# A change to a kernel

A Trainium2 kernel in raw Bass. Each change is traced through the code before it is run; then its result is given, and at the end why.

## The inputs

From the reference program:

~~~python
kernel_name = 'mk_perceiver_d2_seqx_r8_e2c65c'
~~~

The reference program's inputs, by name, type and shape:

~~~text
x: float32 [4, 128, 128]
ctx_1024: float32 [4, 2048, 128]
L0_xattn_Wq: float32 [128, 128]
L0_xattn_bq: float32 [128]
L0_xattn_Wk: float32 [128, 128]
L0_xattn_bk: float32 [128]
L0_xattn_Wv: float32 [128, 128]
L0_xattn_bv: float32 [128]
L0_xattn_Wo: float32 [128, 128]
L0_xattn_bo: float32 [128]
L0_attn_W_in: float32 [128, 512]
L0_attn_conv_w: float32 [256, 1, 4]
L0_attn_conv_b: float32 [256]
L0_attn_W_x: float32 [256, 40]
L0_attn_W_dt: float32 [8, 256]
L0_attn_b_dt: float32 [256]
L0_attn_A_log: float32 [256, 16]
L0_attn_D: float32 [256]
L0_attn_W_out: float32 [256, 128]
L0_ffn_w_gate: float32 [512, 128]
L0_ffn_w_up: float32 [512, 128]
L0_ffn_w_down: float32 [128, 512]
L1_xattn_Wg: float32 [128, 128]
L1_xattn_bg: float32 [128]
L1_xattn_Wo: float32 [128, 128]
L1_xattn_bo: float32 [128]
L1_attn_w_qkv: float32 [384, 128]
L1_attn_w_proj: float32 [128, 128]
L1_attn_b_proj: float32 [128]
L1_attn_rel_bias_table: float32 [32, 16]
L1_ffn_W1: float32 [512, 128]
L1_ffn_b1: float32 [512]
L1_ffn_W2: float32 [128, 512]
L1_ffn_b2: float32 [128]
~~~

## The kernel

This version passes the check below. Parts that the changes do not touch are left out, as marked.

~~~python
from contextlib import ExitStack
import concourse.bass as bass
from concourse import mybir
ALU = mybir.AluOpType
ACT = mybir.ActivationFunctionType
F32 = mybir.dt.float32
BF16 = mybir.dt.bfloat16
AX = mybir.AxisListType.X
P = 128
NB = 4
D = 128
T = NB * P
# ... lines 13 to 21 left out
INNER = 512
# ... lines 23 to 34 left out
COLS = [("bq", 1), ("bk", 1), ("bv", 1), ("head_mask", HG), ("conv_b", DH), ("b_dt", DH), ("d_skip", DH),
        ("a_log", DH * NS), ("b1", IC), ("bg", 1), ("one_hot", BC), ("woT", D)]
# ... lines 37 to 48 left out
FIRST = {"heads": {7: 0, 11: 1, 14: 2}, "inverse": {7: 0, 11: 1, 15: 2, 18: 3}, "scale": {7: 0, 11: 1, 15: 2, 19: 3},
         "project": {7: 0, 11: 1, 17: 2}, "add": {8: 0, 12: 1, 16: 2, 20: 3}, "moments": {8: 0, 14: 1, 16: 2, 20: 3},
         "rstd": {8: 0, 17: 1, 19: 2, 20: 3}, "norm": {9: 0, 15: 1, 19: 2, 21: 3}, "turned": {17: 0, 18: 1, 19: 2, 21: 3}}
LATER = {"heads": VALUES, "inverse": VALUES, "scale": SCALE, "project": PROJECT, "add": ADD, "moments": ADD, "rstd": RSTD,
# ... lines 53 to 67 left out
SSM_GROUPS = [(0, 2, [(1, 0), (1, 2 * P)], (0, 0)), (2, 3, [(2, 0), (2, P)], (7, 2 * P)),
# ... lines 69 to 75 left out
def two_layers(nc, early, cols, late, rows, ctx_T, taps, ctx, out):
    st = ExitStack()
    with st:
        def sb(name, shape, dt=F32):
            return st.enter_context(nc.sbuf_tensor(name, shape, dt))
# ... lines 81 to 103 left out
        X = [E("x").rearrange("p (b d) -> p b d", b=NB)]
# ... lines 105 to 144 left out
            return flat.rearrange(f"p ({' '.join(names)}) -> p {' '.join(names)}", **dict(zip(names, shape)))
        decay = turn("ssm", [NDA, T])
        wz = turn("heads", [HG, NG, HG, HD], at=used["ssm"])
        u = turn("ssm", [DH, T])
        gate = turn("ssm", [DH, T])
        bc_parts = sb("bc_parts", [3 * BC, T], BF16)
        delta = turn("ssm", [DH, T])
        du = turn("ssm", [DH, T])
        a_neg = sb("a_neg", [P, DH, NS])
        loop_at = used["ssm"]
        w_tap = turn("ssm", [CONV, DH * P])
        xn_pad = turn("ssm", [NB, CONV - 1 + P])
        used["ssm"] = loop_at + 4 * T
        sp = turn("ssm", [DH, 3, T])
        bc_rest = turn("ssm", [T])
        dt_low = turn("ssm", [T])
        bc_f32 = dt_low[0:BC, :]
        state = turn("ssm", [3, T], at=loop_at)
        read = turn("ssm", [3, T])
        skip = turn("skip", [DH, P], at=loop_at + 12 * T)
        y2 = turn("ssm", [DH, T])
        du_T = turn("ssm", [NB, DH, P])
        du_B = turn("ssm", [2, NB, DH, P])
        c_region = turn("ssm", [3, T])
        b_tok = sb("b_tok", [P, NB, NS])
        c_own = sb("c_own", [P, 2, T])
        c_dram = nc.dram_tensor("c_scratch", (NS, T), F32)
        w_red = sb("w_red", [P, 5])
        w_scale = sb("w_scale", [P, 5])
        w_inv = sb("w_inv", [P, 5])
        w_tmp = sb("w_tmp", [P, INNER])
        w_abs = w_tmp
        q_heads = turn("heads", [HG, T], at=8960)
        probs_T = turn("heads", [2 * NG, HG, P])
        w_names = ["w_gateT", "w_upT", "w_downT", "w1T", "w2T"]
        wq = [sb(f"wq_{n}", [P, INNER], BF16) for n in w_names]
        w_pair = sb("w_pair", [2, 1])
        w_diag = sb("w_diag", [2, 2])
        q_abs = sb("q_abs", [P, NB])
        q_step = sb("q_step", [P, NB])
        q_inv = sb("q_inv", [P, NB])
        q_mul = sb("q_mul", [P, NB])
        q_gate = sb("q_gate", [P, NB])
        q_up = sb("q_up", [P, NB])
        q_rnd = turn("swiglu", [NB, D])
        xq = sb("xq", [P, NB, D], BF16)
        xq_T = sb("xq_T", [P, T], BF16)
        sw = turn("swiglu", [NB, INNER])
        hid = turn("swiglu_rest", [NB, INNER], at=8960)
        h_abs = sb("h_abs", [P, NB])
        h_step = sb("h_step", [P, NB])
        h_inv = sb("h_inv", [P, NB])
        h_mul = sb("h_mul", [P, NB])
        h_out = sb("h_out", [P, NB])
        h_rnd = turn("swiglu_rest", [NB, INNER])
        hq = turn("swiglu_rest", [NB, INNER], BF16)
        hq_T = turn("swiglu_rest", [NB, IC, P], BF16)
        neg_biased = turn("self", [3, HG, P])
# ... lines 203 to 209 stand in the diff
        inv = sb("inv", [P, NB])
        p2 = turn("gated", [2, 4, 512])
        p2_T = turn("gated", [4, 4, P])
        mix_T = turn("gated", [2, P])
        g_T = turn("gated", [T])
        rel_bias = turn("gated", [NH, P])
        ext = sb("ext", [P, 2, 2, IC])
        ext_row = sb("ext_row", [2 * IC, 2])
        ident_255 = sb("ident_255", [2 * IC, 2 * IC])
        neg_round = sb("neg_round", [P, 1])
        rng = sb("rng", [P, 2, 2])
        zs = sb("zs", [P, 2, 8])
        t1 = turn("mlp", [T])
        t2 = turn("mlp", [T])
        h_T = turn("mlp", [IC, T])
        h_r1 = turn("mlp", [IC, T])
        h_r2 = turn("mlp", [IC, T])
        h_q = turn("mlp", [IC, T], BF16)
        bank = [st.enter_context(nc.psum_tensor(f"bank{i}", [P, 512], F32)) for i in range(8)]
        def spread_bank(n):
            return BY_B.index(n) % 2 * 2
        def c_rows(n):
            if n < 2:
                return c_own[:, n, :]
            if n < 5:
                return c_region[:, n - 2, :]
            if n < 8:
                return (xn_T[:, :], k_T[:, :], xb[:, :, :].rearrange("p b d -> p (b d)"))[n - 5]
            if n < 12:
                return diff[:, n - 8].rearrange("p h k -> p (h k)")
            return X[n - 9].rearrange("p b d -> p (b d)")
        def c_full(n):
            n0, n1 = C_GROUPS[c_group(n)]
            return 16 * (n1 - n0)
        def c_group(n):
            return next(i for i, (n0, n1) in enumerate(C_GROUPS) if n0 <= n < n1)
        def drives_before(k):
            return k - DH * sum(n < k // DH for n in BY_PE)
        def step_bank(w):
            return bank[(FIRST_BANKS + LATER_BANKS)[w]]
        def late_proj(b):
            return bank[b - 1][:, 0:P]
        def turned_xn(n, b):
            if n == 2 and b >= 2:
                return bank[7][:, 3 * P:4 * P]
            at = bank[[7, 6, 5 + b % 2, 7 if b == 3 else b][n]]
            return at[:, b * P:b * P + P]
        def turned_hq(b):
            return bank[5 + b % 2][:, 0:256].bitcast(BF16)
        def down_at(b):
            return (bank[0][:, 0:D], bank[7][:, 0:D], bank[7][:, 3 * P:4 * P], bank[6][:, 3 * P:4 * P])[b]
        def queries_at(b):
            return (bank[7][:, P:2 * P], bank[4][:, P:2 * P], bank[7][:, P:2 * P], bank[7][:, 2 * P:3 * P])[b]
        def turned_xq(b):
            return bank[0 if b % 2 else 7][:, 0:P // 2].bitcast(BF16)
        def kv_bank(v, r):
            return bank[4 if v == 0 and r == 1 else 6]
# ... lines 267 to 273 left out
        names = """taps_in early_in cols_in cols_rest_in k_bias v_bias_ps v_bias late_in rows_in bias_out bias_in stored consts ones_set eps_set act_step dve_step
            pool_step w_red w_abs w_pair w_diag w_all w_scaled w_quant bias_vec bias_sb ln_mv ln_rstd xn xnT xnT_sb x_ready
# ... lines 276 to 278 left out
            decay drive drive_pe b_tok_ps b_tok duT duT_sb du_B state read y y2 out_ps q_mul q_rnd h_mul h_rnd xq q_gate xqT xqT_sb gate_ps up_ps silu
            hid hq hqT hqT_sb down g_ps g_sb g_scores c_gate_ps c_gate row_max shift p2 p2T p2T_sb mix mix_sb
            fin ext ext_ps ext_row rng z_inv z_out xnT_all xq8 hid_ps hid_sb h_round h_clip h_q h_q_last down8""".split()
        S = {n: sem("s_" + n) for n in names}
# ... lines 283 to 286 left out
        def done(ins, name):
            return ins.then_inc(S[name], 1)
        block = st.enter_context(nc.Block())
        @block.sync
        def _(sp_):
# ... lines 292 to 294 left out
            sp_.dma_start(cols_sb[:, 0:small], cols[:, 0:small]).then_inc(S["cols_in"], 16)
            sp_.dma_start(ctx_T_sb[:, 0, NC // 2:NC, :], ctx_T[0][:, NC // 2:NC, :]).then_inc(ctx_T_rest_in, 16)
            for b in range(1, NB):
                sp_.dma_start(ctx_T_sb[:, b, :, :], ctx_T[b]).then_inc(ctx_T_in[b], 16)
                if b == 1:
                    sp_.dma_start(cols_sb[:, small:], cols[:, small:]).then_inc(S["cols_rest_in"], 16)
# ... lines 301 to 324 left out
        def _(pool):
            steps = [0]
            def link(ins):
                done(ins, "pool_step")
                steps[0] += 1
                pool.wait_ge(S["pool_step"], steps[0])
            done(pool.memset(ones[:, :], 1.0), "ones_set")
            link(pool.memset(wz[:, :, :, :, :].rearrange("p j g k d -> p (j g k d)"), 0.0))
            done(pool.memset(v_heads[:, :, :, :, :, :].rearrange("p b j g k d -> p (b j g k d)"), 0.0), "pads")
            link(pool.memset(ones_heads[:, :, :, :].rearrange("p j k d -> p (j k d)"), 0.0))
# ... lines 335 to 343 left out
            def add_bias(i, name):
# ... lines 345 to 349 left out
                done(pool.tensor_tensor(xb[:, :, :], X[i], row(name)[:, None, :].to_broadcast([P, NB, D]), ALU.add),
# ... lines 351 to 353 left out
            link(pool.tensor_tensor(own_half[:, :], masks[:, :, 0], masks[:, :, 1], ALU.add))
# ... lines 355 to 361 left out
            def quantise_weight(i):
# ... lines 363 to 365 left out
                link(pool.tensor_scalar(w_tmp[:, :], L(w_names[i]), w_inv[:, i:i + 1], ROUND, ALU.mult, ALU.add))
                link(pool.tensor_scalar(w_tmp[:, :], w_tmp[:, :], ROUND + top_q, ROUND - top_q, ALU.min, ALU.max))
                done(pool.tensor_scalar(wq[i][:, :], w_tmp[:, :], -ROUND, 1.0, ALU.add, ALU.mult), "w_quant")
# ... lines 369 to 377 left out
            done(pool.tensor_tensor(delta[:, 1, :], du[:, 1, :], sp[:, 1, 1, :], ALU.add), "delta_rest")
# ... lines 379 to 387 left out
                done(pool.tensor_tensor(read[:, k % 3, :], state[:, k % 3, :], c_rows(n), ALU.mult), "read")
            for b in (2, 3):
                pool.wait_ge(S["xn"], 2 * NB + 2)
                pool.wait_ge(S["ln_rstd"], 2 * NB + b + 1)
                done(pool.tensor_scalar(xn[:, b, :], X[2][:, b, :], mv[:, b, 0:1], rstd[:, b:b + 1],
                                        ALU.subtract, ALU.mult), "xn")
            for b in (2, 3):
                pool.wait_ge(S["q_mul"], 2)
                link(pool.tensor_scalar(q_rnd[:, b, :], xn[:, b, :], q_mul[:, b:b + 1], ROUND, ALU.mult, ALU.add))
                done(pool.tensor_scalar(xq[:, b, :], q_rnd[:, b, :], -ROUND, None, ALU.add), "xq")
            for b in (2, 3):
                pool.wait_ge(S["h_mul"], 2)
                link(pool.tensor_scalar(h_rnd[:, b, :], hid[:, b, :], h_mul[:, b:b + 1], ROUND, ALU.mult, ALU.add))
                done(pool.tensor_scalar(hq[:, b, :], h_rnd[:, b, :], -ROUND, None, ALU.add), "hq")
# ... lines 402 to 406 left out
            for t in range(1, 4 * NB):
# ... lines 408 to 410 left out
                done(pool.tensor_tensor(diff[:, w % 4], neg_biased[:, t % 3],
                                        neg_max[:, w % 4, :, None].to_broadcast([P, HG, P]), ALU.subtract), "diff")
            add_bias(5, "b2")
        @block.scalar
        def _(act):
            steps = [0]
            def link(ins):
                done(ins, "act_step")
                steps[0] += 1
                act.wait_ge(S["act_step"], steps[0])
            def rsqrt_var(i, b):
                act.wait_ge(S["ln_mv"], NB * i + b + 1)
                link(act.activation(lnv[:, b:b + 1], mv[:, b, 1:2], ACT.Ln, bias=eps_col[:, :]))
                done(act.activation(rstd[:, b:b + 1], lnv[:, b:b + 1], ACT.Exp, scale=-0.5), "ln_rstd")
            def copy_xn_T(n, b):
# ... lines 426 to 429 left out
                done(act.activation(dst, turned_xn(n, b), ACT.Copy), "xnT_sb")
# ... lines 431 to 435 left out
            def channel_inputs(i):
                b0, b1, conv_at, _ = SSM_GROUPS[i]
                n = (b1 - b0) * P
                for hf in range(DH):
# ... lines 440 to 442 left out
                    done(act.activation(u[:, hf, b0 * P:b1 * P], bank[at][:, col:col + n], ACT.Silu,
                                        bias=C("conv_b", hf)), "u")
            def gates(i):
                b0, b1, _, (gate_bank, at) = SSM_GROUPS[i]
                n = (b1 - b0) * P
                act.wait_ge(S["gates_ps"], i + 1)
                done(act.activation(gate[:, :, b0 * P:b1 * P],
# ... lines 450 to 511 left out
            link(act.activation(a_rates, C("a_log", 0, DH * NS), ACT.Exp))
# ... lines 513 to 528 left out
            for hf in range(DH):
                act.wait_ge(S["sp_abs"], hf + 1)
                link(act.activation(sp[:, hf, 2, :], sp[:, hf, 0, :], ACT.Exp, scale=-1.0))
# ... lines 532 to 590 left out
            def copy_g(b):
                act.wait_ge(S["g_ps"], b + 1)
                done(act.activation(g_T[:, b * P:b * P + P], queries_at(b), ACT.Copy), "g_sb")
# ... lines 594 to 605 left out
            for b in range(NB):
                act.wait_ge(S["shift"], b + 1)
                for g in range(4):
# ... lines 609 to 612 left out
                    done(act.activation(p2[:, b % 2, g, :], bank[g][:, :], ACT.Exp, bias=shift[:, b:b + 1],
# ... lines 614 to 641 left out
            for c in range(IC):
                act.wait_ge(S["hid_ps"], c + 1)
                done(act.activation(h_T[:, c, :], bank[c][:, :], ACT.Gelu, scale=zs[:, 0, 5:6],
                                    bias=C("b1", c)), "hid_sb")
# ... lines 646 to 655 left out
        def _(dve):
            steps = [0]
            def link(ins):
                done(ins, "dve_step")
                steps[0] += 1
                dve.wait_ge(S["dve_step"], steps[0])
# ... lines 662 to 667 left out
            def moments(i, b):
                if i:
                    dve.wait_ge(S["x_ready"], NB * (i - 1) + b + 1)
                link(dve.bn_stats(stats[:, b, :], X[i][:, b, :]))
                done(dve.bn_aggr(mv[:, b, :], stats[:, b, :]), "ln_mv")
            def normed(i, b):
                dve.wait_ge(S["ln_rstd"], NB * i + b + 1)
                done(dve.tensor_scalar(xn[:, b, :], X[i][:, b, :], mv[:, b, 0:1], rstd[:, b:b + 1],
                                       ALU.subtract, ALU.mult), "xn")
# ... lines 677 to 681 left out
            def keys_values(v):
# ... lines 683 to 685 left out
                for r in range(2):
# ... lines 687 to 689 left out
                    ins = dve.tensor_tensor(own_values(v, half * r, half), turned[:, slot:slot + half], bias, ALU.add)
                done(ins, "v_sb")
            def reduce_weight(i):
                dve.wait_ge(S["late_in"], 16)
                done(dve.tensor_reduce(w_red[:, i:i + 1], L(w_names[i]), AX, ALU.max, apply_absolute_value=True), "w_red")
            def weight_sums():
                dve.wait_ge(S["bias_vec"], 1)
                done(dve.tensor_copy(bias_vec[:, :], bank[6][0:NH, 2 * P:4 * P]), "bias_sb")
                link(dve.tensor_scalar(w_scale[:, 0:3], bank[6][:, 0:3], 1.0 / (INNER * D), 1e-5, ALU.mult, ALU.max))
                done(dve.reciprocal(w_inv[:, 0:3], w_scale[:, 0:3]), "w_scaled")
            def weight_maxima():
                dve.wait_ge(S["w_pair"], 1)
                link(dve.tensor_reduce(w_pair[:, :], bank[6][0:2, P:2 * P], AX, ALU.max))
                done(dve.tensor_scalar(w_diag[:, :], ident[0:2, 0:2], w_pair[:, 0:1], None, ALU.mult), "w_diag")
            def weight_inverses():
                dve.wait_ge(S["w_all"], 1)
                link(dve.tensor_scalar(w_scale[:, 3:5], bank[6][:, 8:10], INV127, 1e-8, ALU.mult, ALU.max))
                done(dve.reciprocal(w_inv[:, 3:5], w_scale[:, 3:5]), "w_scaled")
            def queries(ph, b):
                dve.wait_ge(S["q_ps"], (2 if b else 1) if ph == 0 else 3 + b // (NB - 1))
                dve.wait_ge(S["cols_in"], 16)
                cols = slice(b * P, b * P + P)
                q = bank[5][:, None, cols].to_broadcast([P, HG, P])
                mask = C("head_mask", 0, HG)[:, :, None].to_broadcast([P, HG, P])
                if ph == 0:
                    ins = dve.scalar_tensor_tensor(q_heads[:, :, cols], q, C("bq"), mask, ALU.add, ALU.mult)
                else:
                    ins = dve.tensor_tensor(q_heads[:, :, cols], q, mask, ALU.mult)
# ... lines 718 to 723 left out
            def maximum_of(w):
                dve.wait_ge(S["scores"], w + 1)
                done(dve.tensor_reduce(neg_max[:, w % 4, :], step_bank(w)[:, :].rearrange("p (h k) -> p h k", h=HG),
                                       AX, ALU.max, negate=True), "neg_max")
            def difference(w):
# ... lines 729 to 731 left out
                done(dve.tensor_tensor(diff[:, w % 4], step_bank(w)[:, :].rearrange("p (h k) -> p h k", h=HG),
                                       neg_max[:, w % 4, :, None].to_broadcast([P, HG, P]), ALU.add), "diff")
            def biased(w):
# ... lines 735 to 739 left out
                for j in range(HG):
                    ins = dve.tensor_tensor_reduce(neg_biased[:, t % 3, j, :], src[:, j, :],
                                                   rel_bias[:, HG * g + j, :], -1.0, HIGHEST,
                                                   ALU.add, ALU.min, neg_max[:, w % 4, j:j + 1])
                done(ins, "neg_max")
            def token_extremes(b):
                dve.wait_ge(S["xn"], 5 * NB + b + 1)
                dve.tensor_reduce(ext[:, 0, 0, b:b + 1], xn[:, b, :], AX, ALU.max)
                done(dve.tensor_reduce(ext[:, 0, 1, b:b + 1], xn[:, b, :], AX, ALU.min, negate=True), "ext")
            def attention(ph):
                i_out = 1 if ph == 0 else 5
                for t in range(STEPS[ph]):
# ... lines 752 to 761 left out
                    elif ph == 1 and t < 4 * NB:
                        biased(16 + t)
                        if t == 0:
                            dve.wait_ge(S["neg_max"], 17)
                            done(dve.tensor_tensor(diff[:, 0], neg_biased[:, 0],
                                                   neg_max[:, 0, :, None].to_broadcast([P, HG, P]), ALU.subtract), "diff")
# ... lines 768 to 776 left out
                    if batch_at(ph, t, "add") is not None:
                        b = batch_at(ph, t, "add")
# ... lines 779 to 781 left out
                        done(dve.tensor_tensor(X[i_out][:, b, :], bank[5][:, 2 * P:3 * P], xb[:, b, :], ALU.add),
# ... lines 783 to 791 left out
            def range_of_all(i):
                dve.wait_ge(S["ext_ps"], 2 * i + 1)
                done(dve.tensor_reduce(ext_row[:, i:i + 1], bank[7][0:2 * IC, 384:512], AX, ALU.max), "ext_row")
                dve.wait_ge(S["ext_ps"], 2 * i + 2)
                link(dve.tensor_reduce(rng[:, i, :], bank[7][:, 256:256 + 2 * IC].rearrange("p (m c) -> p m c", m=2),
                                       AX, ALU.max))
            def affine_step(i):
                z = zs[:, i, :]
                link(dve.tensor_scalar(z[:, 0:1], rng[:, i, 0:1], rng[:, i, 1:2], 1e-8, ALU.add, ALU.max))
                done(dve.reciprocal(z[:, 1:2], z[:, 0:1]), "z_inv")
                dve.wait_ge(S["z_inv"], i + 1)
            def affine_bounds(i, w):
# ... lines 804 to 807 left out
                link(dve.tensor_scalar(z[:, 2:3], z[:, 7:8], ROUND, ROUND, ALU.add, ALU.max))
                link(dve.tensor_scalar(z[:, 6:7], z[:, 2:3], ROUND + 255.0, -1.0, ALU.min, ALU.mult))
                mark(dve.tensor_scalar(z[:, 3:4], z[:, 6:7], 2.0 * ROUND, None, ALU.add))
                link(dve.tensor_scalar(z[:, 4:5], z[:, 6:7], 2.0 * ROUND, 255.0, ALU.add, ALU.add))
            done(dve.memset(eps_col[:, :], EPS), "eps_set")
            link(dve.memset(round_col[:, :], ROUND))
            link(dve.memset(neg_round[:, :], -ROUND))
# ... lines 815 to 832 left out
            for rest, end in ((bank[6], 2 * BC), (bc_rest, BC)):
                link(dve.tensor_tensor(bc_rest[0:end, :], rest[0:end, :], bc_parts[0:end, :], ALU.subtract))
                done(dve.tensor_copy(bc_parts[0:end, :], bc_rest[0:end, :]), "bc_parts")
                dve.wait_ge(S["bc_parts"], 1 if end > BC else 2)
            for hf in range(DH):
                dve.wait_ge(S["sp_abs"], hf + 1)
                done(dve.tensor_scalar(du[:, hf, :], bank[4 + hf][:, :], C("b_dt", hf), 0.0, ALU.add, ALU.max), "dt_base")
            dve.wait_ge(S["dt_base"], 1)
            dve.wait_ge(S["sp_exp"], 1)
            done(dve.tensor_tensor(delta[:, 0, :], du[:, 0, :], sp[:, 0, 1, :], ALU.add), "delta")
# ... lines 843 to 853 left out
            for k in range(NS * DH):
# ... lines 855 to 867 left out
                done(dve.tensor_tensor_scan(state[:, k % 3, :], decay[:, k % NDA, :], bank[3 + k % 3][:, :], 0.0,
                                            ALU.mult, ALU.add), "state")
# ... lines 870 to 885 left out
            for b in range(NB):
                dve.wait_ge(S["out_ps"], b + 1)
                done(dve.tensor_tensor(X[2][:, b, :], bank[b][:, 0:P], X[1][:, b, :], ALU.add), "x_ready")
# ... lines 889 to 894 left out
            def token_steps(src, size, step, inv, mul, pair, ready, between=()):
                cols = slice(2 * pair, 2 * pair + 2)
                between = list(between) + [None] * 3
                at = mark(dve.tensor_reduce(size[:, cols], src[:, cols, :], AX, ALU.max, apply_absolute_value=True))
                if between[0]:
                    between[0]()
                after(at)
                at = mark(dve.tensor_scalar(step[:, cols], size[:, cols], 1e-5, None, ALU.max))
                if between[1]:
                    between[1]()
                after(at)
                at = mark(dve.reciprocal(inv[:, cols], step[:, cols]))
                if between[2]:
                    between[2]()
                after(at)
                done(dve.tensor_scalar(mul[:, cols], inv[:, cols], 127.0, None, ALU.mult), ready)
            def rounded(src, mul, rnd, dst, b, ready):
                link(dve.tensor_scalar(rnd[:, b, :], src[:, b, :], mul[:, b:b + 1], ROUND, ALU.mult, ALU.add))
                done(dve.tensor_scalar(dst[:, b, :], rnd[:, b, :], -ROUND, None, ALU.add), ready)
            dve.wait_ge(S["xn"], 2 * NB + 2)
            token_steps(xn, q_abs, q_step, q_inv, q_mul, 0, "q_mul")
            dve.wait_ge(S["q_mul"], 1)
            for b in (0, 1):
                rounded(xn, q_mul, q_rnd, xq, b, "xq")
            def gate_up_scales(pair):
                cols = slice(2 * pair, 2 * pair + 2)
                dve.wait_ge(S["w_scaled"], 1)
                done(dve.tensor_scalar(q_gate[:, cols], q_step[:, cols], w_scale[:, 0:1], INV127, ALU.mult, ALU.mult),
                     "q_gate")
                return mark(dve.tensor_scalar(q_up[:, cols], q_step[:, cols], w_scale[:, 1:2], INV127,
                                              ALU.mult, ALU.mult))
            gate_up_scales(0)
            dve.wait_ge(S["xn"], 3 * NB)
            token_steps(xn, q_abs, q_step, q_inv, q_mul, 1, "q_mul")
            after(gate_up_scales(1))
            def hidden(b):
                dve.wait_ge(S["silu"], b + 1)
                dve.wait_ge(S["up_ps"], b + 1)
                done(dve.scalar_tensor_tensor(hid[:, b, :], bank[3 + b % 2][:, :], q_up[:, b:b + 1], sw[:, b, :],
                                              ALU.mult, ALU.mult), "hid")
            def out_scale(pair):
                cols = slice(2 * pair, 2 * pair + 2)
                link(dve.tensor_scalar(h_out[:, cols], h_step[:, cols], w_scale[:, 2:3], INV127, ALU.mult, ALU.mult))
            def swiglu_out(b):
                dve.wait_ge(S["down"], b + 1)
                done(dve.scalar_tensor_tensor(X[3][:, b, :], down_at(b), h_out[:, b:b + 1], X[2][:, b, :],
                                              ALU.mult, ALU.add), "x_ready")
            hidden(0)
            hidden(1)
            dve.wait_ge(S["hid"], 2)
            token_steps(hid, h_abs, h_step, h_inv, h_mul, 0, "h_mul")
            dve.wait_ge(S["h_mul"], 1)
            for b in (0, 1):
                rounded(hid, h_mul, h_rnd, hq, b, "hq")
            out_scale(0)
            swiglu_out(0)
            stats_at = spread_of(3, 0)
            swiglu_out(1)
            averaged(0)
            stats_at = spread_of(3, 1)
            averaged(1)
            hidden(2)
            normed(3, 0)
            normed(3, 1)
            hidden(3)
            def maximum(b, g):
                dve.wait_ge(S["g_scores"], 4 * b + g + 1)
# ... lines 962 to 970 stand in the diff
                link(dve.reciprocal(inv[:, b:b + 1], sums[:, b:b + 1]))
                dve.wait_ge(S["fin"], b + 1)
# ... lines 973 to 990 stand in the diff
            for b in range(NB):
                for g in range(4):
                    w = 4 * b + g
                    dve.wait_ge(S["p2T"], w + 1)
                    if w >= 4:
                        dve.wait_ge(S["mix"], w - 3)
                    done(dve.tensor_copy(p2_T[:, w % 4].rearrange("p c q -> p (c q)"), bank[4 + w % 2][:, :]), "p2T_sb")
                    if b == 0 and g == 1:
                        swiglu_out(3)
                        moments(3, 3)
                    if b == 0 and g == 2:
                        normed(3, 3)
                    if b + 1 < NB:
                        maximum(b + 1, g)
# ... lines 1005 to 1011 stand in the diff
                if b + 1 < NB:
                    shifts(b + 1)
                if b >= 1:
                    normed(4, b - 1)
            finish_gated(NB - 1)
            moments(4, NB - 1)
            queries(1, 0)
            normed(4, NB - 1)
            attention(1)
            def late_moments(b):
                dve.wait_ge(S["proj"], NB + b + 1)
                link(dve.bn_stats(stats[:, b, :], late_proj(b)))
                done(dve.bn_aggr(mv[:, b, :], stats[:, b, :]), "ln_mv")
            def late_normed(b):
                dve.wait_ge(S["ln_rstd"], 5 * NB + b + 1)
                done(dve.tensor_scalar(xn[:, b, :], late_proj(b), mv[:, b, 0:1], rstd[:, b:b + 1],
                                       ALU.subtract, ALU.mult), "xn")
            late_moments(2)
            scaled(2 * NB - 1)
            late_normed(2)
            late_moments(3)
            token_extremes(2)
            late_normed(3)
            token_extremes(3)
            range_of_all(0)
            affine_step(0)
            dve.wait_ge(S["xnT_all"], 1)
            rounded_at = mark(dve.tensor_scalar(t1, bank[6][:, :], zs[:, 0, 1:2], ROUND, ALU.mult, ALU.add))
            affine_bounds(0, 3)
            after(rounded_at)
            link(dve.tensor_scalar(t2, t1, zs[:, 0, 3:4], zs[:, 0, 4:5], ALU.max, ALU.min))
            done(dve.tensor_scalar(xq_T[:, :], t2, -ROUND, None, ALU.add), "xq8")
            for c in range(IC):
                dve.wait_ge(S["hid_sb"], c + 1)
                dve.tensor_reduce(ext[:, 1, 0, c:c + 1], h_T[:, c, :], AX, ALU.max)
                ins = dve.tensor_reduce(ext[:, 1, 1, c:c + 1], h_T[:, c, :], AX, ALU.min, negate=True)
            done(ins, "ext")
            range_of_all(1)
            affine_step(1)
            last = IC - 1
            rounded_at = mark(dve.tensor_scalar(h_r1[:, last, :], h_T[:, last, :], zs[:, 1, 1:2], ROUND,
                                                ALU.mult, ALU.add))
            affine_bounds(1, 4)
            def clip(c):
                if c == last:
                    after(rounded_at)
                else:
                    dve.wait_ge(S["h_round"], c + 1)
                ins = dve.tensor_scalar(h_r2[:, c, :], h_r1[:, c, :], zs[:, 1, 3:4], zs[:, 1, 4:5], ALU.max, ALU.min)
                return done(ins, "h_clip") if c == last else mark(ins)
            def quantised(c):
                done(dve.tensor_scalar(h_q[:, c, :], h_r2[:, c, :], -ROUND, None, ALU.add), "h_q")
            first_at = clip(0)
            clip(last)
            after(first_at)
            quantised(0)
            for c in (1, 2):
# ... lines 1069 to 1072 left out
            for b in range(NB):
                dve.wait_ge(S["down8"], b + 1)
                done(dve.scalar_tensor_tensor(X[6][:, b, :], bank[3 + b][:, 0:D], zs[:, 1, 5:6], xb[:, b, :],
                                              ALU.mult, ALU.add), "x_ready")
        @block.tensor
        def _(pe):
            def mm(dst, lhsT, rhs, start=True, stop=True):
                return pe.matmul(dst, lhsT, rhs, start=start, stop=stop)
            def turn_xn(i, n, b):
                pe.wait_ge(S["xn"], NB * i + b + 1)
                if n == 3:
                    pe.wait_ge(S["p2"] if b < 3 else S["x_ready"], 4 * NB)
                elif n == 1:
                    pe.wait_ge(S["xnT_sb"], NB + b)
                    if b == 0:
                        pe.wait_ge(S["w_scaled"], 1)
                elif n == 0 and b >= 1:
                    pe.wait_ge(S["xnT_sb"], b)
                elif b >= 2:
                    pe.wait_ge(S["xnT_sb"], NB * n + b - 1)
                if n == 0 and b == 0:
                    pe.wait_ge(S["wz"], 1)
                done(pe.transpose(turned_xn(n, b), xn[:, b, :], ident), "xnT")
# ... lines 1096 to 1126 left out
            def pair_of_maxima():
                pe.wait_ge(S["xnT_sb"], 2 * NB)
# ... lines 1129 to 1133 left out
            def channels(i, part):
                b0, b1, conv_at, (gate_bank, at) = SSM_GROUPS[i]
                n = (b1 - b0) * P
                pe.wait_ge(S["xnT_sb"], NB + b1)
                if part == "gates":
                    for hf in range(DH):
                        ins = mm(bank[gate_bank][:, at + hf * n:at + hf * n + n],
                                 L("w_in")[:, (DH + hf) * P:(DH + hf + 1) * P], xn_pad[:, b0:b1, CONV - 1:])
# ... lines 1142 to 1145 left out
                for j in range(CONV):
                    ins = mm(bank[conv_bank][:, col:col + n], w_tap[:, j, part * P:part * P + P],
                             xn_pad[:, b0:b1, j:j + P], j == 0, j == CONV - 1)
                done(ins, "conv_ps")
            def self_queries_keys(b0, b1):
                cols = slice(b0 * P, b1 * P)
                pe.wait_ge(S["xnT_sb"], 3 * NB + b1)
                if b0:
                    pe.wait_ge(S["q_heads"], NB + b0)
                    pe.wait_ge(S["k_sb"], 2 * NB + b0)
                done(mm(bank[5][:, cols], L("wqkvT")[:, 0:D], xn_T[:, cols]), "q_ps")
                done(mm(bank[6][:, cols], L("wqkvT")[:, D:2 * D], xn_T[:, cols]), "kv_ps")
            def self_values():
                pe.wait_ge(S["xnT_sb"], 4 * NB)
# ... lines 1160 to 1189 left out
            def scores(ph, t, strips=2):
                b, g0 = t // NG, t % NG
                cols = slice(b * P, b * P + P)
# ... lines 1193 to 1205 left out
                for j in range(HG):
                    keys = k_T[:, cols] if ph else kv_T(b, j // (HG // 2))
                    for i in range(strips):
                        rows = slice(32 * (g0 + i), 32 * (g0 + i) + 32)
                        ins = mm(step_bank(16 * ph + t + i)[:, j * P:j * P + P], q_heads[rows, j, cols], keys[rows, :])
# ... lines 1211 to 1220 left out
            def attention(ph):
                for t in range(4 * NB + LAG if ph == 0 else STEPS[ph]):
# ... lines 1223 to 1226 left out
                    if ph == 0 and t == 0:
                        turn_xn(0, 0, 2)
                        pe.wait_ge(S["k_sb"], 2)
                        done(mm(kv_bank(0, 1)[:, 0:P], C("bv").to_broadcast([P, P]), ident), "v_bias_ps")
                        turn_xn(0, 0, 3)
                    if ph == 0 and t % NG == 0 and t // NG < NB:
                        turn_values(t // NG)
                    if ph == 0 and t == 1:
                        pe.wait_ge(S["xnT_sb"], NB)
# ... lines 1236 to 1248 left out
                    if ph == 1 and t == LAST_TURN:
                        turn_xn(4, 3, NB - 1)
# ... lines 1251 to 1261 left out
            turn_xn(0, 0, 0)
            pe.wait_ge(S["xnT_sb"], 1)
            done(mm(bank[5][:, 0:P], E("wqT"), xn_T[:, 0:P]), "q_ps")
            turn_xn(0, 0, 1)
# ... lines 1266 to 1269 left out
            turn_xn(1, 1, 0)
            heads(0, NB - 1)
            turn_xn(1, 1, 1)
            channels(0, 0)
            turn_xn(1, 1, 2)
            project(0, NB - 1)
            channels(0, 1)
            turn_xn(1, 1, 3)
# ... lines 1278 to 1286 left out
            for i, (b0, b1, _, _) in enumerate(SSM_GROUPS):
                cols = slice(b0 * P, b1 * P)
                for hf in range(DH):
# ... lines 1290 to 1292 left out
                    ins = mm(bank[6][0:DBC, cols], L("w_x")[:, hf * DBC:(hf + 1) * DBC], u[:, hf, cols],
# ... lines 1294 to 1325 left out
            def drive(k):
                n, hf = k // DH, k % DH
                pe.wait_ge(S["du_B"], BY_PE.index(n) + 1)
                pe.wait_ge(S["state"], k - 2)
                for b in range(NB):
                    ins = pe.transpose(bank[3 + k % 3][:, b * P:b * P + P], du_B[:, BY_PE.index(n) % 2, b, hf, :], ident)
                done(ins, "drive_pe")
            spread_b(0)
            spread_b(1)
            tokens_of_b()
            pe.wait_ge(S["skip"], DH)
            for hf in range(DH):
                mm(bank[6 + hf][:, :], skip[:, hf, :], u[:, hf, :], True, False)
            pe.wait_ge(S["b_tok"], 1)
            keep_warm(FILLS["loop"], 1)
            turn_du(0)
            for k in range(NS * DH):
                n, hf = k // DH, k % DH
                if k == 1:
                    turn_du(1)
                if hf == 0 and n + 2 in BY_B:
                    spread_b(n + 2)
                if (k + 3) // DH in BY_PE:
                    drive(k + 3)
                if k == NS * DH - 1:
                    pe.wait_ge(S["read_last"], 1)
                else:
                    pe.wait_ge(S["read"], k + 1)
                done(mm(bank[6 + hf][:, :], ident, read[:, k % 3, :], False, n == NS - 1), "y")
            for hf in range(DH):
                pe.wait_ge(S["y2"], hf + 1)
                for b in range(NB):
                    ins = mm(bank[b][:, 0:P], y2[:, hf, b * P:b * P + P],
                             L("w_out")[:, hf * D:hf * D + D], hf == 0, hf == DH - 1)
                    if hf == DH - 1:
                        done(ins, "out_ps")
            def turn_xq(b):
                pe.wait_ge(S["xq"], b + 1)
                if b >= 2:
                    pe.wait_ge(S["xqT_sb"], b - 1)
                done(pe.transpose(turned_xq(b), xq[:, b, :], ident_b[:, :]), "xqT")
            def gate_up(b):
                pe.wait_ge(S["w_quant"], 2)
                pe.wait_ge(S["xqT_sb"], b + 1)
                if b >= 2:
                    pe.wait_ge(S["silu"], b - 1)
                done(mm(bank[1 + b % 2][:, :], xq_T[:, b * P:b * P + P], wq[0][:, :]), "gate_ps")
                if b >= 2:
                    pe.wait_ge(S["hid"], b - 1)
                done(mm(bank[3 + b % 2][:, :], xq_T[:, b * P:b * P + P], wq[1][:, :]), "up_ps")
            def turn_hidden(b):
                pe.wait_ge(S["hq"], b + 1)
                if b >= 2:
                    pe.wait_ge(S["xnT_sb"], 2 * NB + b - 1)
                for c in range(IC):
                    ins = pe.transpose(turned_hq(b)[:, c * P:c * P + P], hq[:, b, c * P:c * P + P], ident_b[:, :])
                done(ins, "hqT")
            def down(b):
                pe.wait_ge(S["w_quant"], 3)
                pe.wait_ge(S["hqT_sb"], b + 1)
                if b == 2:
                    pe.wait_ge(S["c_gate"], 1)
                for c in range(IC):
                    ins = mm(down_at(b), hq_T[:, b, c, :], wq[2][:, c * P:c * P + P],
                             c == 0, c == IC - 1)
                done(ins, "down")
            keep_warm(FILLS["swiglu_in"], 5)
            turn_xq(0)
            turn_xq(1)
            gate_up(0)
            gate_up(1)
            keep_warm(FILLS["gates"], 5)
            turn_xq(2)
            gate_up(2)
            turn_xq(3)
            gate_up(3)
            keep_warm(FILLS["gates_rest"], 5)
            for b in (0, 1):
                turn_hidden(b)
            for b in (0, 1):
                down(b)
            keep_warm(FILLS["gated_in"], 1)
            def gated_queries(b):
                pe.wait_ge(S["xnT_sb"], 2 * NB + b + 1)
                if b == 1:
                    pe.wait_ge(S["hid"], NB)
# ... lines 1412 to 1421 stand in the diff
                if b >= 1:
                    pe.wait_ge(S["p2"], 4 * (b - 1) + g + 1)
                done(mm(bank[g][:, :], g_T[:, b * P:b * P + P],
                        ctx_T_sb[:, b, 4 * g:4 * g + 4, :].rearrange("p c k -> p (c k)")), "g_scores")
            def mix(b, g):
                w = 4 * b + g
                pe.wait_ge(ctx_in[b], 16)
                pe.wait_ge(S["p2T_sb"], w + 1)
                if g == 0 and b >= 1:
                    pe.wait_ge(S["mix_sb"], b)
                elif w == 0:
                    pe.wait_ge(S["x_ready"], 3 * NB)
                for c in range(4):
                    ins = mm(bank[6][:, (b % 2) * P:(b % 2) * P + P], ctx_sb[:, b, HG * c + g, :], p2_T[:, w % 4, c, :],
                             g == 0 and c == 0, g == 3 and c == 3)
                done(ins, "mix")
            def project_mix(b):
                pe.wait_ge(S["mix_sb"], b + 1)
                if b >= 1:
                    pe.wait_ge(S["x_ready"], 3 * NB + b)
                else:
                    pe.wait_ge(S["c_gate"], 2)
# ... lines 1444 to 1456 stand in the diff
            for b in range(NB):
                for g in range(4):
                    w = 4 * b + g
                    pe.wait_ge(S["p2"], w + 1)
                    if w >= 2:
                        pe.wait_ge(S["p2T_sb"], w - 1)
                    for c in range(4):
                        ins = pe.transpose(bank[4 + w % 2][:, c * P:c * P + P], p2[:, b % 2, g, c * P:c * P + P], ident)
                    done(ins, "p2T")
                    if b == 0 and g == 1:
                        down(3)
                    if b + 1 < NB:
                        gated_scores(b + 1, g)
                    if b == 0 and g == 0:
                        turn_hidden(3)
                    if b == 0 and g == 1:
                        turn_xn(3, 2, 2)
# ... lines 1474 to 1480 stand in the diff
                    if b == 0 and g == 2:
                        pe.wait_ge(S["g_sb"], 3)
                        turn_xn(3, 2, 3)
                    if g == 1 and b >= 1:
                        project_mix(b - 1)
                mix(b, 2)
                mix(b, 3)
            for b in range(NB - 1):
                turn_xn(4, 3, b)
            project_mix(NB - 1)
            self_queries_keys(0, NB - 1)
            attention(1)
            def late_project(b):
                v = NB + b
                pe.wait_ge(S["xb_ready"], 3)
                pe.wait_ge(S["neg_max"], 8 * NB)
                mm(late_proj(b), ident, xb[:, b, :], True, False)
                pe.wait_ge(S["attn"], v + 1)
                done(mm(late_proj(b), attn_T[:, v % 2, :], L("w_projT"), False, True), "proj")
            def turn_last_xn(b):
                pe.wait_ge(S["xn"], 5 * NB + b + 1)
                ins = pe.transpose(bank[6][:, b * P:b * P + P], xn[:, b, :], ident)
                if b == NB - 1:
                    done(ins, "xnT_all")
            def extremes(i):
                pe.wait_ge(S["ext"], NB + i)
                done(pe.transpose(bank[7][0:2 * IC, 384:512], ext[:, i, :, :].rearrange("p m c -> p (m c)"), ident),
                     "ext_ps")
                pe.wait_ge(S["ext_row"], i + 1)
                done(mm(bank[7][:, 256:256 + 2 * IC], ext_row[:, i:i + 1].to_broadcast([2 * IC, P]), ident_255[:, :]),
                     "ext_ps")
            turn_diff(8 * NB - 2)
            turn_diff(8 * NB - 1)
            late_project(2)
            heads(1, 3)
            late_project(3)
            for b in range(NB):
                turn_last_xn(b)
            pe.wait_ge(S["consts"], 3)
            extremes(0)
            keep_warm(FILLS["bounds"], 4)
            pe.wait_ge(S["xq8"], 1)
            pe.wait_ge(S["x_ready"], 5 * NB)
            pe.wait_ge(S["w_quant"], 5)
            for c in range(IC):
                done(mm(bank[c][:, :], wq[3][:, c * P:c * P + P], xq_T[:, :]), "hid_ps")
            keep_warm(FILLS["hidden"], 4)
            extremes(1)
            keep_warm(FILLS["rounded"], 4)
            for i, c in enumerate((0, 1, IC - 1, 2)):
                if c == IC - 1:
                    pe.wait_ge(S["h_q_last"], 1)
                else:
                    pe.wait_ge(S["h_q"], c + 1)
                for b in range(NB):
                    ins = mm(bank[3 + b][:, 0:D], h_q[:, c, b * P:b * P + P], wq[4][:, c * P:c * P + P],
                             i == 0, i == IC - 1)
                    if i == IC - 1:
                        done(ins, "down8")
def buckets():
# ... lines 1541 to 1545 left out
    large = exact + (np.log(np.maximum(dist, 1).astype(np.float32) / np.float32(exact)) / np.float32(math.log(far / exact))
# ... lines 1547 to 1551 left out
def packed(inputs):
# ... lines 1553 to 1575 left out
    cols = {"bq": col(a["L0_xattn_bq"]), "bk": col(a["L0_xattn_bk"]), "bv": col(a["L0_xattn_bv"]), "head_mask": head_mask,
            "conv_b": col(a["L0_attn_conv_b"]),
            "b_dt": col(a["L0_attn_b_dt"]), "d_skip": col(a["L0_attn_D"]), "a_log": by_chunk(a["L0_attn_A_log"]),
            "b1": col(a["L1_ffn_b1"]), "bg": col(a["L1_xattn_bg"]), "one_hot": one_hot,
# ... lines 1580 to 1587 left out
    return {
        "early": np.ascontiguousarray(np.concatenate([early[n] for n, _ in EARLY], 1)),
        "cols": np.ascontiguousarray(np.concatenate([cols[n] for n, _ in COLS], 1)),
# ... lines 1591 to 1606 left out
~~~

## The check

Each version is built for the chip and then run in the instruction-level simulator with its race detector on. The run must end, and the outputs must be finite and agree with the reference within bounds. A version can fail by a data race, a semaphore race, a deadlock, NaN or inf, wrong values, a read of memory that it has not written, or a refusal by the build. The simulator fills memory that was never written with NaN and refuses most reads of bytes that still belong to an earlier tile. The race detector takes semaphore waits and drains, with what follows from them, as order. Queue order serves between TensorE's matmuls and transposes, except in the row-tile case below; on another engine it does not order a compute instruction's write after an earlier compute instruction's read, whatever the distance. It also counts as data races, when nothing orders them, two engines on one PSUM bank and 32-partition quadrant, reads included; two matmuls from different row tiles of one tiling mode into one bank and quadrant; and two Pool instructions in which different Q7 cores both read or both write the same 16 partitions, the cores being counted from each operand's start partition. A wait on an engine's compute instruction covers its earlier compute instructions. Most reads of SBUF or PSUM bytes last written under another tensor's name are refused, padding included.

## Change 1, to the kernel above

~~~diff
--- before.py
+++ after.py
@@ -203,7 +203,6 @@
         c_gate = sb("c_gate", [P, NB])
         row_max = sb("row_max", [P, NB, 4])
         top = sb("top", [P, NB])
-        top_c = sb("top_c", [P, NB])
         shift = sb("shift", [P, NB])
         part_sum = sb("part_sum", [P, NB, 4])
         sums = sb("sums", [P, NB])
@@ -962,9 +961,9 @@
                 done(dve.tensor_reduce(row_max[:, b, g:g + 1], bank[g][:, :], AX, ALU.max), "row_max")
             def shifts(b):
                 dve.wait_ge(S["row_max"], 4 * b + 4)
-                link(dve.tensor_reduce(top[:, b:b + 1], row_max[:, b, :], AX, ALU.max))
-                link(dve.tensor_tensor(top_c[:, b:b + 1], top[:, b:b + 1], c_gate[:, b:b + 1], ALU.add))
-                done(dve.tensor_tensor(shift[:, b:b + 1], c_gate[:, b:b + 1], top_c[:, b:b + 1], ALU.subtract), "shift")
+                link(dve.tensor_reduce(top[:, b:b + 1], row_max[:, b, :], AX, ALU.max, negate=True))
+                done(dve.scalar_tensor_tensor(shift[:, b:b + 1], top[:, b:b + 1], c_gate[:, b:b + 1], c_gate[:, b:b + 1],
+                                              ALU.subtract, ALU.add), "shift")
             def finish_gated(b):
                 dve.wait_ge(S["p2"], 4 * b + 4)
                 link(dve.tensor_reduce(sums[:, b:b + 1], part_sum[:, b, :], AX, ALU.add))
@@ -973,18 +972,16 @@
                 dve.wait_ge(S["xb_ready"], 2)
                 done(dve.scalar_tensor_tensor(X[4][:, b, :], bank[7][:, 128 + (b % 2) * P:256 + (b % 2) * P],
                                               inv[:, b:b + 1], xb[:, b, :], ALU.mult, ALU.add), "x_ready")
-            def gate_columns(pair):
-                cols = slice(2 * pair, 2 * pair + 2)
-                dve.wait_ge(S["c_gate_ps"], pair + 1)
-                done(dve.tensor_copy(c_gate[:, cols], bank[7][:, cols]), "c_gate")
-                dve.wait_ge(S["c_gate"], pair + 1)
+            def gate_columns(b0, b1):
+                dve.wait_ge(S["c_gate_ps"], 2 if b0 else 1)
+                done(dve.tensor_copy(c_gate[:, b0:b1], bank[7][:, b0:b1]), "c_gate")
+                dve.wait_ge(S["c_gate"], 2 if b0 else 1)
             dve.wait_ge(S["hid"], NB)
-            token_steps(hid, h_abs, h_step, h_inv, h_mul, 1, "h_mul", [lambda: maximum(0, 0)])
+            token_steps(hid, h_abs, h_step, h_inv, h_mul, 1, "h_mul", [lambda: gate_columns(0, 1), lambda: maximum(0, 0)])
             out_scale(1)
             maximum(0, 1)
             maximum(0, 2)
             maximum(0, 3)
-            gate_columns(0)
             shifts(0)
             swiglu_out(2)
             moments(3, 2)
@@ -1005,7 +1002,7 @@
                     if b == 0 and g == 0:
                         normed(3, 2)
                     if b == 1 and g == 0:
-                        gate_columns(1)
+                        gate_columns(1, NB)
                     if g == 2 and b >= 1:
                         finish_gated(b - 1)
                         moments(4, b - 1)
@@ -1412,10 +1409,10 @@
                 elif b == 0:
                     pe.wait_ge(S["x_ready"], 2 * NB + 2)
                 done(mm(queries_at(b), L("wgT"), xn_T[:, b * P:b * P + P]), "g_ps")
-            def gate_columns(pair):
-                pe.wait_ge(S["xnT_sb"], 2 * NB + 2 * pair + 2)
-                pe.wait_ge(S["g_sb"], 2 * pair + 1)
-                for b in (2 * pair, 2 * pair + 1):
+            def gate_columns(b0, b1):
+                pe.wait_ge(S["xnT_sb"], 2 * NB + b1)
+                pe.wait_ge(S["g_sb"], b0 + 1)
+                for b in range(b0, b1):
                     ins = mm(bank[7][:, b:b + 1], xn_T[:, b * P:b * P + P], C("bg"))
                 done(ins, "c_gate_ps")
             def gated_scores(b, g):
@@ -1444,13 +1441,12 @@
                 done(mm(bank[7][:, 128 + (b % 2) * P:256 + (b % 2) * P], mix_T[:, b % 2, :], L("wo1")), "fin")
             turn_xn(3, 2, 0)
             gated_queries(0)
-            pe.wait_ge(S["g_sb"], 1)
+            gate_columns(0, 1)
             for g in range(4):
                 gated_scores(0, g)
-                if g == 1:
-                    turn_xn(3, 2, 1)
+            pe.wait_ge(S["c_gate"], 1)
+            turn_xn(3, 2, 1)
             gated_queries(1)
-            gate_columns(0)
             pe.wait_ge(S["g_sb"], 2)
             turn_hidden(2)
             down(2)
@@ -1474,7 +1470,7 @@
                     if b == 0 and g == 2:
                         gated_queries(2)
                     if b == 0 and g == 3:
-                        gate_columns(1)
+                        gate_columns(1, NB)
                         gated_queries(3)
                     if g >= 2:
                         mix(b, g - 2)
~~~

### Trace

1. The hunks in order:
   - The `top_c` tensor is dropped.
   - `shifts(b)` becomes a negated reduce into `top`, then one `scalar_tensor_tensor` over `top` and `c_gate[:, b:b + 1]`, incrementing `shift`.
   - Vector `gate_columns` takes `(b0, b1)` and copies `bank[7][:, b0:b1]` to `c_gate[:, b0:b1]`. Call `(0, 1)` moves into `token_steps`, where `maximum(0, 0)` shifts to the second gap. The old `gate_columns(0)` before `shifts(0)` goes.
   - The call at b = 1, g = 0 becomes `(1, NB)`.
   - PE `gate_columns` takes `(b0, b1)`, waiting on `xnT_sb` and `g_sb`.
   - PE prologue: `gate_columns(0, 1)` replaces the `g_sb` wait, `turn_xn(3, 2, 1)` moves behind all four scores and a wait `c_gate >= 1`, and the old `gate_columns(0)` goes.
   - The PE call at b = 0, g = 3 becomes `(1, NB)`.

2. Does the new shift formula keep the value? The old one was c − fl(top + c). The new one forms fl(−top − c) = −fl(top + c), then adds c, giving the same rounded result. The operands are fp32 [P, 1] in SBUF, one of them a pointer scalar, all starting at partition 0, so quadrants agree. The reduce into `top` is closed by `link` before the read. No printed line still uses `top_c`. This closes.

3. Is PE's first write to `bank[7][:, 0:1]` ordered? `down(1)` used `bank[7][:, 0:D]`, read by `swiglu_out(1)`. `gated_queries(0)` waits `x_ready >= 10`, which is that read. ScalarE reads `queries_at(0)`, also in bank 7, and `gate_columns(0, 1)` waits `g_sb >= 1`. It waits `xnT_sb >= 9` for `xn_T` columns 0:128. Vector copies after `c_gate_ps >= 1`. PE next uses banks 0 to 3, then waits `c_gate >= 1` before banks 6, 4, 5 and finally bank 7 in `down(2)`. The Trainium skill's PSUM page makes same-bank, same-quadrant access a collision even at disjoint columns; those waits keep the engines apart.

4. Did the moved `turn_xn(3, 2, 1)` protect scores (0, 2) and (0, 3)? Bank 3 was last read by `hidden(2)`. `turn_xn(3, 2, 0)` waits `xn >= 13`, which is `normed(3, 0)`, and that follows `hidden(2)` on Vector. Bank 3 closes. Bank 2 was read by silu(3) on ScalarE, whose order is in left-out lines. `g_sb >= 1` is still waited before the scores and covers it if silu(3) precedes `copy_g(0)`. The position of silu(3) is not printed, so no finding rests on it.

5. Can the new wait `c_gate >= 1` before `turn_xn(3, 2, 1)` close a cycle? Vector reaches the copy after `hid >= 4`, so after silu(3) and `up_ps` 4. `up_ps` 4 comes from `gate_up(3)`, earlier on PE. A cycle would need ScalarE to copy the turned batch 1 before silu(3). In the previous version scores (0, 2) overwrote bank 2 after only `g_sb` 1 and `xn` 14. For that to be race-free, silu(3) had to precede `copy_g(0)` or the rstd behind `normed(3, 1)`; both come ahead of the batch 1 copy. No cycle follows.

6. Is the weaker `g_sb` wait in the second PE call safe? It was `2 * 1 + 1` = 3 and is now `b0 + 1` = 2, while `gated_queries(2)` writes `bank[7][:, P:2 * P]`, read by `copy_g(2)`. At b = 0, g = 2 PE runs `pe.wait_ge(S["g_sb"], 3)` before `turn_xn(3, 2, 3)`, one trip earlier. At g = 3 the `xnT_sb` wait is 2·4 + 4 = 12, covering the batch 3 copy out of bank 7. Columns 1, 2, 3 are then written and `c_gate_ps` becomes 2. This closes.

7. Semaphore counts: `c_gate_ps` and `c_gate` each still reach 2. `down(2)` needs `c_gate` 1 and `project_mix(0)` at b = 1, g = 1 needs 2, incremented by Vector at b = 1, g = 0. These waits are reachable.

8. Who writes each `c_gate` column before `shifts` reads it? `gate_columns(0, 1)` writes column 0 alone. `shifts(0)` reads column 0, which is good. In Vector's main loop at b = 0 the trips g = 0..3 run `maximum(1, g)` and no gate copy. After them comes `if b + 1 < NB: shifts(b + 1)`, thus `shifts(1)`, which reads `c_gate[:, 1:2]` both as pointer scalar and as in1. The only writer of column 1 is `gate_columns(1, NB)`, guarded by `if b == 1 and g == 0`, later in the same engine's program. Formerly `gate_columns(0)` wrote columns 0:2 before the loop, so column 1 was ready. Now it is not.

9. Could any other line fill column 1 first? `c_gate` is its own `sb` tensor of [P, NB] and the printed code writes it only through these copies. No printed memset covers it. On every schedule `shifts(1)` reads bytes not yet written under that name.

10. Could the detector report a race first, the late copy writing over what `shifts(1)` read? The `shift` increment to 2 releases ScalarE's batch 1 exponentials. PE waits for them through `p2 >= 5` before `p2T` 5, and Vector waits `p2T >= 5` at w = 4 before the copy. The write is ordered after the read, so no race arises there.

11. Later batches: `shifts(2)` and `shifts(3)` run after the copy at b = 1, g = 0, so columns 2 and 3 are ready. Only batch 1 is hit. The NaN filling column 1 would pass through `shift` into `p2` and onward, but the unwritten read comes before that.

12. Ranking: the certain fault is `shifts(1)` reading `c_gate[:, 1:2]` before its first write. The unseen silu order is at most a possibility. The forecast is a failure by a read of never-written memory, with NaN as its downstream sign.

Verdict before the run: it reads memory that it has not written, or goes out of bounds (chance of passing: 3 in 100).

### Result

The version read memory that it had not written, or went out of bounds.

~~~text
RuntimeError: Attempt to read data for sbuf tensor c_gate (id: 71) accessed memory that's uninitialized
~~~

## Trying a fix

Step 8 found it: the refused `c_gate` read is `shifts(1)` taking column 1, which `gate_columns(1, NB)` fills later. Column 1 needs its own early matmul and copy; `row_max` 1 covers the column 0 copy, so `c_gate` 1 and 2 keep their former meaning.

~~~diff
--- before.py
+++ after.py
@@ -974,7 +974,11 @@
                                               inv[:, b:b + 1], xb[:, b, :], ALU.mult, ALU.add), "x_ready")
             def gate_columns(b0, b1):
-                dve.wait_ge(S["c_gate_ps"], 2 if b0 else 1)
-                done(dve.tensor_copy(c_gate[:, b0:b1], bank[7][:, b0:b1]), "c_gate")
-                dve.wait_ge(S["c_gate"], 2 if b0 else 1)
+                dve.wait_ge(S["c_gate_ps"], b0 + 1)
+                ins = dve.tensor_copy(c_gate[:, b0:b1], bank[7][:, b0:b1])
+                if b0:
+                    done(ins, "c_gate")
+                    dve.wait_ge(S["c_gate"], b0)
+                else:
+                    link(ins)
             dve.wait_ge(S["hid"], NB)
             token_steps(hid, h_abs, h_step, h_inv, h_mul, 1, "h_mul", [lambda: gate_columns(0, 1), lambda: maximum(0, 0)])
@@ -984,4 +988,5 @@
             maximum(0, 3)
             shifts(0)
+            gate_columns(1, 2)
             swiglu_out(2)
             moments(3, 2)
@@ -1003,5 +1008,5 @@
                         normed(3, 2)
                     if b == 1 and g == 0:
-                        gate_columns(1, NB)
+                        gate_columns(2, NB)
                     if g == 2 and b >= 1:
                         finish_gated(b - 1)
@@ -1445,8 +1450,8 @@
             for g in range(4):
                 gated_scores(0, g)
-            pe.wait_ge(S["c_gate"], 1)
+            pe.wait_ge(S["row_max"], 1)
             turn_xn(3, 2, 1)
             gated_queries(1)
-            pe.wait_ge(S["g_sb"], 2)
+            gate_columns(1, 2)
             turn_hidden(2)
             down(2)
@@ -1471,5 +1476,5 @@
                         gated_queries(2)
                     if b == 0 and g == 3:
-                        gate_columns(1, NB)
+                        gate_columns(2, NB)
                         gated_queries(3)
                     if g >= 2:
~~~

Column 1 is copied after `shifts(0)` and before `shifts(1)`. `down(2)` still waits for that copy through `c_gate` 1, and `swiglu_out(2)` already depended on the same PE prefix, so no new cycle is expected. `c_gate_ps` now reaches 3 while `c_gate` still ends at 2. The main remaining risk is a fault that the first hid, such as the unseen silu order on bank 2; this weighs less than the closed chain. Chance of passing: 85 in 100.

The patched version passed the check.

The run confirms the five hunks together, not each alone; the patched version was not run on a chip. The patch cures the fault: `gate_columns(1, 2)` produces and copies column 1 before `shifts(1)`, and column 0 keeps its early copy. It also orders a little more than the copy of column 0 needs: PE now waits for `row_max` 1, so for `maximum(0, 0)` too, before `turn_xn(3, 2, 1)`.

## Why change 1 failed

The check's rule decides: most reads of SBUF or PSUM need an earlier write of the same bytes under the same tensor's name, here column by column. Before the change, `gate_columns(0)` filled columns 0:2 ahead of `shifts(0)`, so the reader one batch ahead was served.

A chip would make the same stale read. The formula computes c − (top + c), so a moderate finite leftover nearly cancels, while a NaN ruins batch 1 and a huge one can, since it rounds `top` away. A ruined batch 1 can also reach the other batches, because `range_of_all(0)` takes one range over all of them. The harm depends on leftover bytes.

The trace in hindsight. The forecast was right, by the right cause; step 8 decided it. Step 10's exclusion of an earlier race also holds. Step 4 and the cycle argument of step 5 rest partly on the unprinted place of the last silu on ScalarE. The failing run bears out step 5's conclusion: Vector got to `shifts(1)` past `swiglu_out(2)`, which needs `down(2)`, and PE issues that after the `c_gate >= 1` wait, so the wait did not deadlock. The patched version puts a `row_max` wait in its place and passed. The trace ranked no second fault above a possibility, and the patched run showed none.

To carry over. When a producer is split or moved so that it fills part of a tensor later, list the first reader of each part and check that a write of that part comes before it, through waits or, on one engine, by program order with a wait or an explicit drain between them. Include readers that run one batch ahead, such as `shifts(b + 1)`.
